# A change to a kernel

A Trainium2 kernel in Tile for eight cores. Each change is traced through the code before it is run; then its result is given, and at the end why.

## The inputs

From the reference program:

~~~python
kernel_name = 'mk_flamingo_gated_d1_seqx_r4_173103'
~~~

The reference program's inputs, by name, type and shape, before any split over the cores:

~~~text
x: bfloat16 [32, 112, 256]
ctx_1024: bfloat16 [32, 375, 256]
g_xattn: bfloat16 [1]
g_ffn: bfloat16 [1]
L0_xattn_Wq: bfloat16 [64, 256]
L0_xattn_bq: bfloat16 [64]
L0_xattn_Wk: bfloat16 [64, 256]
L0_xattn_bk: bfloat16 [64]
L0_xattn_Wv: bfloat16 [256, 256]
L0_xattn_bv: bfloat16 [256]
L0_ffn_Wr: bfloat16 [256, 8]
L0_ffn_norm_w: bfloat16 [8, 256]
L0_ffn_Wg: bfloat16 [8, 256, 512]
L0_ffn_Wu: bfloat16 [8, 256, 512]
L0_ffn_Wd: bfloat16 [8, 512, 256]
L0_ffn_f_norm: bfloat16 [256]
L0_ffn_fWg: bfloat16 [256, 128]
L0_ffn_fWu: bfloat16 [256, 128]
L0_ffn_fWd: bfloat16 [128, 256]
~~~

## The kernel

This version passes the check below.

~~~python
from concourse import mybir
import concourse.bass as bass
from concourse.replica_groups import get_cc_xor_peer_info
import ml_dtypes
import numpy as np
ACT = mybir.ActivationFunctionType
OP = mybir.AluOpType
AX = mybir.AxisListType
F32 = mybir.dt.float32
BF = mybir.dt.bfloat16
I32 = mybir.dt.int32
NB, S, D, SK, E, F = 4, 112, 256, 375, 8, 512
T = NB * S
KJ, KP = 3, 125
CAP = 1024.0
SLOTS = 16
LAG = 3
GROUPS = [list(range(8))]
def input_shard_spec():
    ax = ("core_a", "core_b", "hbm")
    return {"x": (ax, None, None), "ctx_1024": (ax, None, None)}
def _consts():
    b = np.zeros((128, 128 + 112 + 32 + 3 + 32 + 64), np.float32)
    b[:, :128] = np.eye(128)
    b[:112, 128:240] = np.triu(np.ones((112, 112)), 1)
    b[:32, 240:272] = np.tril(np.ones((32, 32)), -1)
    i = np.arange(32)
    b[:32, 272:275] = np.stack([i % 8, i // 8, i + 1], 1)
    b[:, 275:307] = 31 - np.arange(32)
    b[:, 307:371] = (np.arange(8)[None, :] < np.arange(8)[:, None]).astype(np.float32).reshape(-1)
    return b.astype(ml_dtypes.bfloat16)
def kernel(tc, ins, outs):
    nc = tc.nc
    out = outs[0]
    pid = nc.gpsimd.partition_id()
    v, a, g, t, sy = nc.vector, nc.scalar, nc.gpsimd, nc.tensor, nc.sync
    cb_np = _consts()
    cb_d = nc.inline_tensor(cb_np, name="cbf")
    with tc.sbuf_pool(name="c", bufs=1) as cp, tc.sbuf_pool(name="w", bufs=2) as wp, tc.psum_pool(
        name="ps", bufs=1
    ) as pp:
        def psA(shape, dt=F32):
            return pp.tile(shape, dt, tag="A", bufs=2, name="psA")
        def psB(shape, dt=F32):
            return pp.tile(shape, dt, tag="B", bufs=2, name="psB")
        def psT(shape, dt=BF):
            return pp.tile(shape, dt, tag="T", bufs=2, name="pT")
        def psTf(shape):
            return psT(shape, F32)
        xs = cp.tile([S, NB, D], BF, name="xs")
        cb = cp.tile([128, cb_np.shape[1]], BF, name="cb")
        ctx = cp.tile([KP, NB, KJ, D], BF, name="ctx")
        wqk = cp.tile([64, 2, D], BF, name="wqk")
        bqk = cp.tile([64, 2], BF, name="bqk")
        wv = cp.tile([128, 2, D], BF, name="wv")
        bvb = cp.tile([KP, D], BF, name="bvb")
        gg = cp.tile([128, 2], BF, name="gg")
        wr = cp.tile([128, 2, E], BF, name="wr")
        nw9 = cp.tile([9, D], BF, name="nw9")
        fg = cp.tile([128, 2, 128], BF, name="fg")
        fu = cp.tile([128, 2, 128], BF, name="fu")
        fd = cp.tile([128, D], BF, name="fd")
        def load_ctx(b):
            sy.dma_start(out=ctx[:, b], in_=ins["ctx_1024"][b].rearrange("(p j) d -> p j d", j=KJ))
        sy.dma_start(out=xs[:], in_=ins["x"][:].rearrange("b s d -> s b d"))
        a.dma_start(out=cb[:], in_=cb_d[:, :])
        load_ctx(0)
        a.dma_start(out=wqk[:, 1, :], in_=ins["L0_xattn_Wk"][:, :])
        sy.dma_start(out=wqk[:, 0, :], in_=ins["L0_xattn_Wq"][:, :])
        load_ctx(1)
        g.dma_start(out=gg[:, 0:1], in_=ins["g_xattn"][:].partition_broadcast(128))
        g.dma_start(out=bqk[:, 1:2], in_=ins["L0_xattn_bk"][:].unsqueeze(1))
        g.dma_start(out=bqk[:, 0:1], in_=ins["L0_xattn_bq"][:].unsqueeze(1))
        load_ctx(2)
        load_ctx(3)
        g.dma_start(out=gg[:, 1:2], in_=ins["g_ffn"][:].partition_broadcast(128))
        wgu = cp.tile([128, E, 2048], BF, name="wgu")
        wd = cp.tile([128, E, 1024], BF, name="wd")
        wgu5 = wgu[:].rearrange("p e (k g f) -> p e k g f", k=2, g=2)
        sides = [
            lambda: sy.dma_start(out=wv[:], in_=ins["L0_xattn_Wv"][:].rearrange("(k p) d -> p k d", p=128)),
            lambda: sy.dma_start(out=bvb[:], in_=ins["L0_xattn_bv"][:].partition_broadcast(KP)),
            lambda: sy.dma_start(out=nw9[0:8, :], in_=ins["L0_ffn_norm_w"][:, :]),
            lambda: sy.dma_start(out=nw9[8:9, :], in_=ins["L0_ffn_f_norm"][:].unsqueeze(0)),
            lambda: sy.dma_start(out=wr[:], in_=ins["L0_ffn_Wr"][:].rearrange("(p k) e -> p k e", k=2)),
            lambda: sy.dma_start(out=fg[:], in_=ins["L0_ffn_fWg"][:].rearrange("(p k) f -> p k f", k=2)),
            lambda: sy.dma_start(out=fu[:], in_=ins["L0_ffn_fWu"][:].rearrange("(p k) f -> p k f", k=2)),
            lambda: sy.dma_start(out=fd[:], in_=ins["L0_ffn_fWd"][:, :]),
        ]
        for e in range(E):
            for gu, w in ((0, "Wg"), (1, "Wu")):
                if sides:
                    sides.pop(0)()
                sy.dma_start(out=wgu5[:, e, :, gu, :], in_=ins[f"L0_ffn_{w}"][e].rearrange("(p k) f -> p k f", k=2))
        for e in range(E):
            sy.dma_start(out=wd[:, e].rearrange("p (f d) -> p f d", f=4), in_=ins["L0_ffn_Wd"][e].rearrange("(k p) f -> p k f", p=128))
        ident = cb[:, 0:128]
        lt = cb[:S, 128:240]
        lt32 = cb[:32, 240:272]
        desc = cb[:32, 272:275]
        iota = cb[:32, 275:307]
        rlt = cb[:S, 307:371].rearrange("p (a b) -> p a b", a=8)
        ones = cp.tile([S, 128], BF, name="ones")
        pw = cp.tile([S, 2], F32, name="pw")
        ev = cp.tile([S, 2, 2], F32, name="ev")
        y = pp.tile([S, NB, D], F32, name="y")
        yflat = y[:].rearrange("p b d -> p (b d)")
        dm = cp.tile([128, 384], BF, name="dm")
        v.memset(dm[:], 0.0)
        v.memset(ones[:], 1.0)
        v.memset(pw[:], -0.5)
        for i, c in enumerate((1.0, 1.0 + 1e-6, 1e-5, 1e-11)):
            v.memset(ev[:, i // 2, i % 2 : i % 2 + 1], c)
        hot = cp.tile([1, 1], F32, name="hot")
        a.activation(hot[:], dm[0:1, 0:1], ACT.Sigmoid)
        def warm(n, src):
            w = src.shape[1]
            for _ in range(n):
                t.matmul(y[:, 0, 0:w], lhsT=dm[:, 0:S], rhs=src, start=True, stop=True, skip_group_check=True)
        def zero(q):
            t.matmul(yflat[:, q * 512 : (q + 1) * 512], lhsT=dm[:, 0:S], rhs=dm[:, 0:1].to_broadcast([128, 512]), start=True, stop=False, skip_group_check=True)
        def pad():
            t.matmul(y[:, 1, 0:256], lhsT=dm[:, 0:S], rhs=dm[:, 128:384], start=False, stop=False, skip_group_check=True)
        warm(16, dm[:, 128:384])
        with tc.manual_schedule(engines={mybir.EngineType.PE, mybir.EngineType.Activation, mybir.EngineType.DVE, mybir.EngineType.Pool}):
            st = cp.tile([S, NB, 6], F32, name="st")
            mv = cp.tile([S, NB, 2], F32, name="mv")
            rs = cp.tile([S, NB], F32, name="rs")
            xn = cp.tile([S, NB, D], BF, name="xn")
            wqkT = cp.tile([128, 2, 2, 64], BF, name="wqkT")
            ctxT = cp.tile([128, NB, 2, SK], BF, name="ctxT")
            kT = cp.tile([64, NB, SK], BF, name="kT")
            bqf = cp.tile([64, 2], F32, name="bqf")
            xnT = cp.tile([128, 2, T], BF, name="xnT")
            qT = cp.tile([64, T], BF, name="qT")
            tg = cp.tile([128, 2], F32, name="tg")
            wvT = cp.tile([128, 2, D], BF, name="wvT")
            nwT = cp.tile([128, 2, 9], F32, name="nwT")
            sg = cp.tile([KP, NB, KJ, S], BF, name="sg")
            sgs = cp.tile([KP, NB, S], BF, name="sgs")
            uT = cp.tile([128, NB, 2, S], BF, name="uT")
            x1 = cp.tile([S, NB, D], F32, name="x1")
            st2 = cp.tile([S, NB, 6], F32, name="st2")
            mv2 = cp.tile([S, NB, 2], F32, name="mv2")
            sc = cp.tile([S, NB, 2], F32, name="sc")
            h = cp.tile([S, NB, D], BF, name="h")
            hT = cp.tile([128, 2, NB, S], BF, name="hT")
            hf = cp.tile([128, 2, NB, S], BF, name="hf")
            L = cp.tile([S, NB, E], F32, name="L")
            ir = cp.tile([S, NB], F32, name="ir")
            hb = cp.tile([S, NB], F32, name="hb")
            m8 = cp.tile([S, NB, 8], F32, name="m8")
            def ctx_t(b, ps, copy):
                pt = ps([128, 2, KJ, 126], BF)
                for k in range(2):
                    for j in range(KJ):
                        t.transpose(pt[:, k, j, 0:KP], ctx[:, b, j, k * 128 : (k + 1) * 128], ident[:KP, :KP])
                copy(ctxT[:, b].rearrange("p k (j c) -> p k j c", j=KJ), pt[:, :, :, 0:KP])
            def kproj(b, ps, e=None):
                pk = ps([64, SK])
                for k in range(2):
                    t.matmul(pk[:], lhsT=wqkT[:, 1, k, :], rhs=ctxT[:, b, k, :], start=k == 0, stop=k == 1)
                if e is v:
                    v.tensor_scalar(kT[:, b, :], pk[:], bqf[:, 1:2], None, OP.add)
                else:
                    a.activation(kT[:, b, :], pk[:], ACT.Identity, bias=bqf[:, 1:2])
            for q in (0, 2):
                for b in (q, q + 1):
                    v.bn_stats(st[:, b], xs[:, b])
                for b in (q, q + 1):
                    v.bn_aggr(mv[:, b], st[:, b])
                v.tensor_scalar(rs[:, q : q + 2], mv[:, q : q + 2, 1], 1e-5, None, OP.add)
                g.tensor_tensor(rs[:, q : q + 2], rs[:, q : q + 2], pw[:], OP.pow)
                if q == 0:
                    g.tensor_copy(bqf[:], bqk[:])
            def xn_norm(q):
                for b in (q, q + 1):
                    v.tensor_scalar(xn[:, b], xs[:, b], mv[:, b, 0:1], rs[:, b : b + 1], OP.subtract, OP.mult)
            def xn_t(q, ps, copy):
                pt = ps([128, 2, 2 * S], BF)
                for b in range(2):
                    for k in range(2):
                        t.transpose(pt[:, k, b * S : (b + 1) * S], xn[:, q + b, k * 128 : (k + 1) * 128], ident[:S, :S])
                copy(xnT[:, :, q * S : (q + 2) * S], pt[:])
            def qproj(q, ps):
                pq = ps([64, 2 * S])
                r = slice(q * S, (q + 2) * S)
                for k in range(2):
                    t.matmul(pq[:], lhsT=wqkT[:, 0, k, :], rhs=xnT[:, k, r], start=k == 0, stop=k == 1)
                if q:
                    a.activation(qT[:, r], pq[:], ACT.Identity, bias=bqf[:, 0:1])
                else:
                    v.tensor_scalar(qT[:, r], pq[:], bqf[:, 0:1], None, OP.add)
            def scores(b):
                pz = (psA if b % 2 else psB)([KP, KJ, S])
                for j in range(KJ):
                    t.matmul(pz[:, j, :], lhsT=kT[:, b, j * KP : (j + 1) * KP], rhs=qT[:, b * S : (b + 1) * S], start=True, stop=True, skip_group_check=True)
                a.activation(sg[:, b], pz[:], ACT.Sigmoid, scale=0.125)
                g.tensor_tensor(sgs[:, b], sg[:, b, 0], sg[:, b, 1], OP.add)
                g.tensor_tensor(sgs[:, b], sgs[:, b], sg[:, b, 2], OP.add)
            ctx_t(0, psB, a.copy)
            pt = psT([128, 2, 2, 64])
            for i in (1, 0):
                for k in range(2):
                    t.transpose(pt[:, i, k, :], wqk[:, i, k * 128 : (k + 1) * 128], ident[:64, :64])
            v.tensor_copy(wqkT[:], pt[:])
            xn_norm(0)
            warm(2, dm[:, 128:384])
            ctx_t(1, psA, v.tensor_copy)
            xn_t(0, psB, v.tensor_copy)
            xn_norm(2)
            kproj(0, psTf)
            ctx_t(2, psA, v.tensor_copy)
            qproj(0, psB)
            xn_t(2, psT, a.copy)
            ctx_t(3, psT, v.tensor_copy)
            scores(0)
            a.activation(tg[:], gg[:], ACT.Tanh)
            g.tensor_scalar(bvb[:], bvb[:], tg[:KP, 0:1], None, OP.mult)
            kproj(1, psA)
            qproj(2, psTf)
            kproj(2, psTf, v)
            scores(1)
            px = []
            def attend(b):
                pu = psT([128, 2, S], F32)
                for k in range(2):
                    for j in range(KJ):
                        t.matmul(pu[:, k, :], lhsT=ctx[:, b, j, k * 128 : (k + 1) * 128], rhs=sg[:, b, j, :], start=(k == 0 and j == 0), stop=j == KJ - 1, skip_group_check=True)
                if b < 2:
                    v.tensor_scalar(uT[:, b], pu[:], tg[:, 0:1], None, OP.mult)
                else:
                    a.activation(uT[:, b], pu[:], ACT.Copy, scale=tg[:, 0:1])
            def project(b):
                p = (psA if b % 2 else psB)([S, D])
                px.append(p)
                t.matmul(p[:], lhsT=ident[:S, :S], rhs=xs[:, b], start=True, stop=False)
                t.matmul(p[:], lhsT=sgs[:, b], rhs=bvb[:], start=False, stop=False)
                for k in range(2):
                    t.matmul(p[:], lhsT=uT[:, b, k, :], rhs=wvT[:, k, :], start=False, stop=k == 1)
            def stats(b):
                v.bn_stats(st2[:, b], px[b][:])
                v.bn_aggr(mv2[:, b], st2[:, b])
                v.scalar_tensor_tensor(sc[:, b], ev[:, 0], mv2[:, b, 1:2], ev[:, 1], OP.mult, OP.add)
                g.tensor_tensor(sc[:, b], sc[:, b], pw[:], OP.pow)
            def norm(b):
                if b < 2:
                    v.scalar_tensor_tensor(hb[:, b : b + 1], mv2[:, b, 0:1], -1.0, sc[:, b, 1:2], OP.mult, OP.mult)
                    a.activation(h[:, b], px[b][:], ACT.Identity, scale=sc[:, b, 1:2], bias=hb[:, b : b + 1])
                else:
                    v.tensor_scalar(h[:, b], px[b][:], mv2[:, b, 0:1], sc[:, b, 1:2], OP.subtract, OP.mult)
            def turn(lo, hi, copy):
                p = psT([128, 2, hi - lo, S])
                for b in range(lo, hi):
                    if b > lo:
                        zero(0)
                        zero(1)
                    for k in range(2):
                        t.transpose(p[:, k, b - lo, :], h[:, b].rearrange("p (d k) -> p k d", k=2)[:, k], ident[:S, :S])
                copy(hT[:, :, lo:hi], p[:])
            kproj(3, psA, v)
            scores(2)
            attend(0)
            pt = psT([128, 2, D])
            for k in range(2):
                for o in range(2):
                    t.transpose(pt[:, k, o * 128 : (o + 1) * 128], wv[:, o, k * 128 : (k + 1) * 128], ident[:])
            v.tensor_copy(wvT[:], pt[:])
            scores(3)
            attend(1)
            project(0)
            attend(2)
            project(1)
            stats(0)
            attend(3)
            project(2)
            stats(1)
            project(3)
            norm(0)
            stats(2)
            norm(1)
            stats(3)
            zero(0)
            pt = psT([128, 2, 10])
            for k in range(2):
                t.transpose(pt[:, k, 0:9], nw9[:].rearrange("p (d k) -> p k d", k=2)[:, k], ident[:9, :9])
            v.tensor_copy(nwT[:], pt[:, :, 0:9])
            norm(2)
            turn(0, 2, a.copy)
            zero(0)
            zero(1)
            a.copy(x1[:, 0], px[0][:])
            a.copy(x1[:, 1], px[1][:])
            norm(3)
            def fall_h(q):
                for k in range(2):
                    v.tensor_scalar(hf[:, k, q : q + 2], hT[:, k, q : q + 2], nwT[:, k, 8:9], None, OP.mult)
            fall_h(0)
            turn(2, 3, a.copy)
            v.reciprocal(ir[:], sc[:, :, 1])
            v.tensor_tensor(ir[:], sc[:, :, 0], ir[:], OP.mult)
            zero(0)
            zero(1)
            a.copy(x1[:, 2], px[2][:])
            a.copy(x1[:, 3], px[3][:])
            pfg = psA([128, T])
            pfu = psB([128, T])
            def fall_gu(i):
                for k in range(2):
                    t.matmul((pfg, pfu)[i][:], lhsT=(fg, fu)[i][:, k, :], rhs=hf[:, k].rearrange("p b s -> p (b s)"), start=k == 0, stop=k == 1)
            pl = psT([S, NB, E], F32)
            turn(3, 4, v.tensor_copy)
            for b in range(NB):
                if b == NB - 1:
                    zero(0)
                for k in range(2):
                    t.matmul(pl[:, b], lhsT=hT[:, k, b, :], rhs=wr[:, k, :], start=k == 0, stop=k == 1, skip_group_check=True)
            fall_h(2)
            pad()
            fall_gu(0)
            fall_gu(1)
            v.tensor_tensor(L[:], pl[:], ir[:].unsqueeze(2).to_broadcast([S, NB, E]), OP.mult)
            for b in range(NB):
                v.max(m8[:, b], L[:, b])
            mask = cp.tile([S, NB, E], BF, name="mask")
            dl = cp.tile([S, NB, E], F32, name="dl")
            s1 = cp.tile([S, NB, E], F32, name="s1")
            s2 = cp.tile([S, NB, E], F32, name="s2")
            sm = cp.tile([S, NB], F32, name="sm")
            wz = cp.tile([S, 33], F32, name="wz")
            wt = wz[:, 1:33].rearrange("p (b e) -> p b e", b=NB)
            ws = cp.tile([S, NB], F32, name="ws")
            fl = cp.tile([32, 2], F32, name="fl")
            flb = cp.tile([32, 1], BF, name="flb")
            oh = cp.tile([32, 32], BF, name="oh")
            mine = cp.tile([128, E], F32, name="mine")
            every = cp.tile([128, 8, E], F32, name="every")
            loc = cp.tile([S, NB, E], F32, name="loc")
            par = cp.tile([1, 32, 3], I32, name="par")
            cnt = cp.tile([1, 1], I32, name="cnt")
            why = "the list holds only constants of desc, and zeros"
            def load_v(s):
                _, (er, br, wc) = nc.values_load_multi_w_load_instructions(s, engines=[mybir.EngineType.DVE], min_val=0, max_val=32, skip_runtime_bounds_check_because=why)
                er = nc.s_assert_within(er, 0, E - 1, skip_runtime_bounds_check_because=why)
                br = nc.s_assert_within(br, 0, NB - 1, skip_runtime_bounds_check_because=why)
                return er, br, wc
            def load_t(s):
                _, (ep, bp) = nc.values_load_multi_w_load_instructions(s, engines=[mybir.EngineType.PE], min_val=0, max_val=7, skip_runtime_bounds_check_because=why)
                return ep, nc.s_assert_within(bp, 0, NB - 1, skip_runtime_bounds_check_because=why)
            v.tensor_tensor(mask[:], L[:], m8[:, :, 1:2].to_broadcast([S, NB, E]), OP.is_ge)
            v.tensor_tensor(dl[:], L[:], m8[:, :, 0:1].to_broadcast([S, NB, E]), OP.subtract)
            a.activation(s1[:], dl[:], ACT.Sigmoid)
            a.activation(s2[:], dl[:], ACT.Sigmoid, scale=-1.0)
            pc = psT([32, 1], F32)
            t.matmul(pc[:], lhsT=mask[:].rearrange("p b e -> p (b e)"), rhs=ones[:, 0:1], start=True, stop=True)
            ptt = psT([128, E], F32)
            for b in range(NB):
                t.matmul(ptt[:], lhsT=ones[:], rhs=mask[:, b, :], start=b == 0, stop=b == NB - 1)
            v.tensor_scalar(flb[:], pc[:], 0.5, None, OP.is_ge)
            v.tensor_copy(fl[:, 0:1], flb[:])
            pad()
            pc = psT([32, 1], F32)
            t.matmul(pc[:], lhsT=lt32, rhs=flb[:], start=True, stop=True)
            v.tensor_copy(mine[:], ptt[:])
            v.tensor_copy(fl[:, 1:2], pc[:])
            v.tensor_scalar(oh[:], iota, fl[:, 1:2], fl[:, 0:1], OP.is_equal, OP.mult)
            pcn = psB([S, NB, E])
            t.matmul(pcn[:].rearrange("p b e -> p (b e)"), lhsT=lt, rhs=mask[:].rearrange("p b e -> p (b e)"), start=True, stop=False, skip_group_check=True)
            for b in range(NB - 1):
                n = NB - 1 - b
                t.matmul(pcn[:, b + 1 :, :], lhsT=ones[:, :S], rhs=mask[:, b : b + 1, :].to_broadcast([S, n, E]), start=False, stop=b == NB - 2, skip_group_check=True)
            with tc.collective(replica_groups=GROUPS, shared_outs=[every[:]], sems=1, stream="cnt") as cc:
                inc = cc.remote_dma_broadcast_einops(every[:], mine[:], remote_sem=cc.sems[0], repeat="R p f -> S p R f")
                cc.wait_inc(cc.sems[0], inc, acquire=[every[:]])
            a.copy(loc[:], pcn[:])
            zero(1)
            pc = psT([1, 4, 32], F32)
            for q in range(3):
                t.matmul(pc[:, q, :], lhsT=desc[:, q : q + 1], rhs=oh[:], start=True, stop=True, skip_group_check=True)
            t.matmul(pc[:, 3, 0:1], lhsT=flb[:], rhs=ones[:32, 0:1], start=True, stop=True, skip_group_check=True)
            v.tensor_copy(par[:].rearrange("p s q -> p q s"), pc[:, 0:3, :])
            pad()
            pad()
            def load_four(e):
                four = par[0:1, 32 - SLOTS : 36 - SLOTS, 0:3].rearrange("p s q -> p (s q)")
                _, r = nc.values_load_multi_w_load_instructions(four, engines=[e], min_val=0, max_val=32, skip_runtime_bounds_check_because=why)
                return [(nc.s_assert_within(r[q], 0, E - 1, skip_runtime_bounds_check_because=why), nc.s_assert_within(r[q + 1], 0, NB - 1, skip_runtime_bounds_check_because=why), r[q + 2]) for q in (0, 3, 6, 9)]
            first_t = load_four(mybir.EngineType.PE)
            first = load_four(mybir.EngineType.DVE)
            t.matmul(yflat[:, 0:32], lhsT=dm[:, 0:S], rhs=wgu[:, :, 0:2048:512], start=True, stop=False, skip_group_check=True)
            live = {}
            def scale(u):
                er, br, wc = first[u] if u < 4 else load_v(par[0:1, 32 - SLOTS + u, 0:3])
                hs = wp.tile([128, 2, S], BF, name="hs", bufs=3)
                scaled(er, br, hs)
                live[u] = wc, hs
            def scaled(er, br, hs):
                for k in range(2):
                    i = v.tensor_scalar(hs[:, k, :], hT[:, k, bass.ds(br, 1), :].rearrange("p b s -> p (b s)"), nwT[:, k, bass.ds(er, 1)], None, OP.mult)
                return i
            scale(0)
            scale(1)
            v.reciprocal(s2[:], s2[:])
            v.tensor_tensor(s1[:], s1[:], s2[:], OP.mult)
            v.tensor_copy(cnt[:], pc[:, 3, 0:1])
            v.memset(wz[:, 0:1], 0.0)
            v.tensor_reduce(sm[:], s1[:], AX.X, OP.add)
            v.tensor_tensor(s1[:], s1[:], mask[:], OP.mult)
            v.reciprocal(sm[:], sm[:])
            v.tensor_tensor(wt, s1[:], sm[:].unsqueeze(2).to_broadcast([S, NB, E]), OP.mult)
            v.tensor_reduce(ws[:], wt, AX.X, OP.add)
            def prepare(b):
                g.tensor_scalar(pre[:, b], x1[:, b], cA[:, b : b + 1], cB[:, b : b + 1], OP.mult, OP.add)
                g.tensor_scalar(fb[:, b], fb[:, b], ko[:, b : b + 1], None, OP.mult)
                g.tensor_tensor(pre[:, b], fb[:, b], pre[:, b], OP.add)
            def finish(b):
                v.scalar_tensor_tensor(ot[:S, b], y[:, b], kg[:, b : b + 1], pre[:, b], OP.mult, OP.add)
                for arm in tc.SwitchCoreId([mybir.EngineType.Pool], n=128):
                    r = arm.logical % 8
                    if r:
                        to = get_cc_xor_peer_info(arm.logical, r)
                        cc.remote_dma(all_o[b][:, r], ot[:, b], remote_sem=cc.sems[b], pid=to.peer_pid, routing_id=to.peer_routing_id, dma_engine_mask=to.peer_dma_mask)
                    else:
                        if b == 0:
                            cc.wait_entry_barrier(synchronizes=[])
                        total = sum(get_cc_xor_peer_info(arm.logical ^ q, q).peer_dma_mask.bit_count() for q in range(1, 8))
                        cc.wait_inc(cc.sems[b], total, acquire=[all_o[b][:]])
                sy.dma_start(out=out[b], in_=ot[:S, b])
                sy.dma_start(out=out[:, :, :].rearrange("(r b) s d -> b s r d", b=NB)[b, :, 1:8], in_=all_o[b][:S, 1:8])
            gf = cp.tile([128, T], BF, name="gf")
            uf = cp.tile([128, T], BF, name="uf")
            af = cp.tile([128, NB, S], BF, name="af")
            a.activation(gf[:], pfg[:], ACT.Gelu)
            a.copy(uf[:], pfu[:])
            g.tensor_tensor(af[:].rearrange("p b s -> p (b s)"), gf[:], uf[:], OP.mult)
            pre = cp.tile([S, NB, D], F32, name="pre")
            ot = cp.tile([128, NB, D], BF, name="ot")
            g.memset(ot[96:128], 0.0)
            all_o = [cp.tile([128, 8, D], BF, name=f"all_o{b}") for b in range(NB)]
            for b in range(NB):
                for r in range(1, 8):
                    g.memset(all_o[b][:, r], 0.0)
            ko = cp.tile([S, NB], F32, name="ko")
            kg = cp.tile([S, NB], F32, name="kg")
            cA = cp.tile([S, NB], F32, name="cA")
            cB = cp.tile([S, NB], F32, name="cB")
            def coefficients():
                rl = cp.tile([S, 8], F32, name="rl")
                g.tensor_copy(rl[:].unsqueeze(1), rlt[:, bass.ds(pid, 1), :])
                bs = cp.tile([S, E, 8], F32, name="bs")
                g.tensor_tensor(bs[:], every[:S].rearrange("p r e -> p e r"), rl[:].unsqueeze(1).to_broadcast([S, E, 8]), OP.mult)
                for n in (4, 2, 1):
                    g.tensor_tensor(bs[:, :, 0:n], bs[:, :, 0:n], bs[:, :, n : 2 * n], OP.add)
                g.tensor_tensor(loc[:], loc[:], bs[:, :, 0].unsqueeze(1).to_broadcast([S, NB, E]), OP.add)
                g.tensor_scalar(loc[:], loc[:], CAP, None, OP.is_ge)
                g.tensor_tensor(loc[:], loc[:], mask[:], OP.mult)
                for n in (4, 2, 1):
                    g.tensor_tensor(loc[:, :, 0:n], loc[:, :, 0:n], loc[:, :, n : 2 * n], OP.add)
                g.tensor_scalar(ko[:], loc[:, :, 0], 0.5, tg[:S, 1:2], OP.is_ge, OP.mult)
                g.tensor_scalar(kg[:], ko[:], tg[:S, 1:2], -1.0, OP.subtract, OP.mult)
                g.tensor_tensor(cA[:], kg[:], ws[:], OP.mult)
                g.tensor_scalar(cA[:], cA[:], tg[:S, 1:2], None, OP.add)
                g.tensor_tensor(cA[:], cA[:], sc[:, :, 0], OP.mult)
                g.tensor_tensor(cB[:], cA[:], mv2[:, :, 0], OP.mult)
                g.tensor_scalar(cB[:], cB[:], -1.0, None, OP.mult)
                g.tensor_scalar(cA[:], cA[:], 1.0, None, OP.add)
            fb = cp.tile([S, NB, D], BF, name="fb")
            def fall_down(q):
                pf = psT([S, 2, D], F32)
                for b in (q, q + 1):
                    t.matmul(pf[:, b - q], lhsT=af[:, b, :], rhs=fd[:], start=True, stop=True, skip_group_check=True)
                a.copy(fb[:, q : q + 2], pf[:])
                for b in (q, q + 1):
                    prepare(b)
            def more():
                nblk = nc.values_load(cnt[0:1, 0:1], min_val=0, max_val=32, skip_runtime_bounds_check_because=why)
                x = tc.alloc_semaphore("more")
                pg, pu, pt = psA([S, F]), psB([S, F]), psT([128, 4, S])
                hs, gt, at, aT = (wp.tile(sh, BF, name=n + "m", bufs=1) for n, sh in (("hs", [128, 2, S]), ("gt", [S, F]), ("at", [S, 4, 128]), ("aT", [128, 4, S])))
                ends = (mybir.EngineType.PE, mybir.EngineType.Activation, mybir.EngineType.DVE)
                with tc.If(nblk > SLOTS):
                    with tc.tile_critical(name="more"):
                        with nc.Fori(SLOTS, nblk, engines=ends) as i:
                            i = nc.s_assert_within(i, SLOTS, 31, skip_runtime_bounds_check_because=why)
                            c = (i - SLOTS) * 6
                            er, br, wc = load_v(par[0:1, bass.ds(31 - i, 1), 0:3])
                            ep, bp = load_t(par[0:1, bass.ds(31 - i, 1), 0:2])
                            v.wait_ge(x, c)
                            scaled(er, br, hs).then_inc(x, 1)
                            t.wait_ge(x, c + 1)
                            for gu, dst in ((0, pg), (1, pu)):
                                for k in range(2):
                                    mm = t.matmul(dst[:], lhsT=hs[:, k, :], rhs=wgu[:, bass.ds(ep, 1), (k * 2 + gu) * F : (k * 2 + gu + 1) * F], start=k == 0, stop=k == 1)
                            mm.then_inc(x, 1)
                            a.wait_ge(x, c + 2)
                            a.activation(gt[:], pg[:], ACT.Gelu).then_inc(x, 1)
                            v.wait_ge(x, c + 3)
                            v.scalar_tensor_tensor(at[:].rearrange("p f c -> p (f c)"), gt[:], wz[:, bass.ds(wc, 1)], pu[:], OP.mult, OP.mult).then_inc(x, 1)
                            t.wait_ge(x, c + 4)
                            for f in range(4):
                                mm = t.transpose(pt[:, f, :], at[:, f, :], ident[:S, :S])
                            mm.then_inc(x, 1)
                            a.wait_ge(x, c + 5)
                            a.copy(aT[:], pt[:]).then_inc(x, 1)
                            t.wait_ge(x, c + 6)
                            for f in range(4):
                                t.matmul(y[:, bass.ds(bp, 1), :], lhsT=aT[:, f, :], rhs=wd[:, bass.ds(ep, 1), f * D : (f + 1) * D], start=False, stop=False, skip_group_check=True)
            def blocks():
                ends = [SLOTS - 7, SLOTS - 5, SLOTS - 3]
                done = [0]
                def downs(s):
                    for _ in range(2):
                        if LAG <= s and done[0] <= s - 2:
                            ep, bp, aT = live[done[0]]
                            for f in range(4):
                                t.matmul(y[:, bass.ds(bp, 1), :], lhsT=aT[:, f, :], rhs=wd[:, bass.ds(ep, 1), f * D : (f + 1) * D], start=False, stop=False, skip_group_check=True)
                            if done[0] in ends[:2]:
                                finish(ends.index(done[0]))
                            done[0] += 1
                def turns(s):
                    if 0 <= s - 1 < SLOTS:
                        ep, bp, at = live[s - 1]
                        pt = psT([128, 4, S])
                        aT = wp.tile([128, 4, S], BF, name="aT", bufs=LAG + 2)
                        n = 1 if s < SLOTS else 2
                        for i in range(n):
                            if i:
                                pt = psT([128, 4, S])
                            c = slice(i * 4 // n, (i + 1) * 4 // n)
                            for f in range(4)[c]:
                                t.transpose(pt[:, f, :], at[:, f, :], ident[:S, :S])
                            a.copy(aT[:, c], pt[:, c])
                        live[s - 1] = ep, bp, aT
                    downs(s)
                following = first_t[0][:2]
                for s in range(SLOTS + 2):
                    if 1 < s + 1 < SLOTS:
                        scale(s + 1)
                    if s < SLOTS:
                        wc, hs = live[s]
                        ep, bp = following
                        pg = psA([S, F])
                        pu = psB([S, F])
                        for gu, dst in ((0, pg), (1, pu)):
                            for k in range(2):
                                t.matmul(dst[:], lhsT=hs[:, k, :], rhs=wgu[:, bass.ds(ep, 1), (k * 2 + gu) * F : (k * 2 + gu + 1) * F], start=k == 0, stop=k == 1)
                        if s < 3:
                            following = first_t[s + 1][:2]
                        elif s + 1 < SLOTS:
                            following = load_t(par[0:1, 33 - SLOTS + s, 0:2])
                        gt = wp.tile([S, F], BF, name="gt", bufs=3)
                        at = wp.tile([S, 4, 128], BF, name="at", bufs=3)
                        n = 1 if s < SLOTS - 1 else 2
                        for i in range(n):
                            c = slice(i * F // n, (i + 1) * F // n)
                            a.activation(gt[:, c], pg[:, c], ACT.Gelu)
                            v.scalar_tensor_tensor(at[:].rearrange("p f c -> p (f c)")[:, c], gt[:, c], wz[:, bass.ds(wc, 1)], pu[:, c], OP.mult, OP.mult)
                        live[s] = ep, bp, at
                    turns(s)
                    if s == SLOTS - 1:
                        finish(NB - 2)
                    if s in (4, 5):
                        fall_down(2 * s - 8)
                    if s == 6:
                        more()
            coefficients()
            with tc.collective(replica_groups=GROUPS, shared_outs=[o[:] for o in all_o], sems=NB, stream="out") as cc:
                blocks()
                finish(NB - 1)
~~~

## The check

Each version is built for the chip and then run in the instruction-level simulator with its race detector on. The run must end, and the outputs must be finite and agree with the reference within bounds. A version can fail by a data race, a semaphore race, a deadlock, NaN or inf, wrong values, a read of memory that it has not written, or a refusal by the build. The simulator fills memory that was never written with NaN and refuses most reads of bytes that still belong to an earlier tile. Tile gives a tile its slot at its first write; tiles of one tag take their slots in the order in which the code first writes them, while other ready work may be reordered; a deadlock over slots is found when the kernel is built.

## Change 1, to the kernel above

~~~diff
--- before.py
+++ after.py
@@ -13,7 +13,7 @@
 T = NB * S
 KJ, KP = 3, 125
 CAP = 1024.0
-SLOTS = 16
+SLOTS = 8
 LAG = 3
 GROUPS = [list(range(8))]
 def input_shard_spec():
@@ -386,6 +386,7 @@
                 _, r = nc.values_load_multi_w_load_instructions(four, engines=[e], min_val=0, max_val=32, skip_runtime_bounds_check_because=why)
                 return [(nc.s_assert_within(r[q], 0, E - 1, skip_runtime_bounds_check_because=why), nc.s_assert_within(r[q + 1], 0, NB - 1, skip_runtime_bounds_check_because=why), r[q + 2]) for q in (0, 3, 6, 9)]
             first_t = load_four(mybir.EngineType.PE)
+            v.reciprocal(s2[:], s2[:])
             first = load_four(mybir.EngineType.DVE)
             t.matmul(yflat[:, 0:32], lhsT=dm[:, 0:S], rhs=wgu[:, :, 0:2048:512], start=True, stop=False, skip_group_check=True)
             live = {}
@@ -400,7 +401,6 @@
                 return i
             scale(0)
             scale(1)
-            v.reciprocal(s2[:], s2[:])
             v.tensor_tensor(s1[:], s1[:], s2[:], OP.mult)
             v.tensor_copy(cnt[:], pc[:, 3, 0:1])
             v.memset(wz[:, 0:1], 0.0)
@@ -561,7 +561,7 @@
                         finish(NB - 2)
                     if s in (4, 5):
                         fall_down(2 * s - 8)
-                    if s == 6:
+                    if s == 0:
                         more()
             coefficients()
             with tc.collective(replica_groups=GROUPS, shared_outs=[o[:] for o in all_o], sems=NB, stream="out") as cc:
~~~

### Trace

1. The hunks:
- `SLOTS = 8` moves `par` indices in `load_four`, `scale` and `following`, the bounds of `more`, the trip count of `blocks`, `ends`, and the step of `finish(NB - 2)`.
- `v.reciprocal(s2[:], s2[:])` moves up, before the DVE register loads. It touches `s2` only.
- `more()` moves from step 6 to step 0. It touches tags A, B and T, the `bufs=1` tiles of `wp`, semaphore `x`, and `y`.

2. Does the list still cover every block? `lt32` counts active blocks with a higher index, and `iota` is 31 minus the column, so rank r lands at `par[31 - r]`. Slot u reads `par[24 + u]`, which is rank 7 - u: slot 0 has rank 7, slot 4 reads `par[28]` (rank 3), slot 7 rank 0. `following` at s = 3 reads `par[33 - 8 + 3]` = `par[28]`, which matches slot 4. `load_four` takes 24..27. `more` runs i = 8..nblk-1 over `par[31 - i]`, indices 23 down to 0. Coverage is complete and disjoint.

3. Are the batch ends right? `ends = [1, 3, 5]`. Each batch has at least two active experts, since the mask keeps the top two. Batch 3 therefore holds ranks 0 and 1 (slots 7, 6), and batches 2, 1, 0 end no later than slots 5, 3, 1. Blocks in `more` come in program order before any `finish`. The sums in `y` are complete by these ends.

4. Reciprocal hunk: `s2` is written by `a.activation(s2[:], dl[:], ACT.Sigmoid, scale=-1.0)` earlier, and the only later reader is `v.tensor_tensor(s1[:], s1[:], s2[:], OP.mult)`. Operands are unchanged SBUF fp32. Closed by that reader still following.

5. `more()` at s = 0. It reads `cnt`, `wz`, `hT`, `nwT`, `par`; `v.tensor_copy(cnt[:], pc[:, 3, 0:1])` and the write of `wt` both stand before `blocks()`. Its tag A and B tiles follow those of slot 0, whose Gelu and `scalar_tensor_tensor` are issued before `more()`, so the earlier tiles have all their readers ahead. Per trip `x` rises by 6: trip i = 8 waits 0..6, i = 9 starts at 6, i = 31 starts at 138. PE's last wait is c + 6, after the copy's sixth increment, and the next trip's DVE wait is that same value. Closed.

6. Is `y` ready for `start=False` at s = 0? `y` spans two banks: batches 0 and 1, then 2 and 3. The `yflat[:, 0:32]` matmul with `start=True` clears bank 0's bits and writes zero to 32 columns. By the Trainium skill on PSUM, a later matmul without `first_mm` overwrites where the bit is clear and adds where it is set, so the first product lands properly. Bank 1 was zeroed by `zero(1)`. Both precede `blocks()`.

7. Walk `downs` by hand with `LAG = 3`. For s = 0..2 nothing runs. At s = 3: `done[0]` = 0 ≤ 1, down of slot 0, then done = 1. Second pass: 1 ≤ 1, down of slot 1, and 1 is in `ends[:2]`, so `finish(0)` is called at s = 3. At s = 4: slot 2 only. At s = 5: slot 3, so `finish(1)`. At s = 7: `finish(2)`. After the loop: `finish(3)`.

8. What does `finish(0)` read? `v.scalar_tensor_tensor(ot[:S, b], y[:, b], kg[:, b : b + 1], pre[:, b], OP.mult, OP.add)`. `kg` comes from `coefficients()`, called before. `pre[:, 0]` is written only in `prepare(0)`, and `prepare` is called only by `fall_down`, under `if s in (4, 5): fall_down(2 * s - 8)`. `fall_down(0)` thus appears at s = 4, after `turns(4)`, while the read appears at s = 3. Does anything else fill `pre`? It is created by `cp.tile([S, NB, D], F32, name="pre")` with no memset; the Pool memsets cover `ot[96:128]` and `all_o` only. With 16 slots `finish(0)` fell at done = 9, s = 11, behind both `fall_down` calls. Now the read precedes every write of `pre` in program order. Dependencies follow that order, so the later write would be ordered after the read rather than before it.

9. The other finishes: `finish(1)` at s = 5 follows `fall_down(0)` at s = 4, which prepares batches 0 and 1. `finish(2)` at s = 7 and `finish(3)` follow `fall_down(2)` at s = 5. Only batch 0 is affected.

10. Weighing: list coverage, accumulation bits and the semaphore of `more` hold. The read of `pre[:, 0]` before its first write is certain on every schedule, since no earlier instruction writes that tile. The unwritten read comes before any NaN in `out` could be compared, so the forecast is a failure as a read of memory never written, with NaN as the lesser alternative label.

Verdict before the run: it reads memory that it has not written, or goes out of bounds (chance of passing: 3 in 100).

### Result

The version read memory that it had not written, or went out of bounds.

~~~text
concourse.bass_interp.WorkerFailure: Worker process crashed during simulation: 1 (exit code 1), 2 (exit code 1), 3 (exit code 1), 4 (exit code 1), 5 (exit code 1), 6 (exit code 1), 7 (exit code 1), 8 (exit code 1)
Worker 1 raised RuntimeError: Attempt to read data for sbuf tensor pre_609 (id: 73) accessed memory that's uninitialized
(The other workers' errors are in this exception's `raised`, and on stderr.)
~~~

## Trying a fix

Step 8 found this fault: the never-written sbuf tensor `pre_609` in Worker 1's message is `pre`, read by `finish(0)` at s = 3, before `fall_down(0)` at s = 4. `SLOTS = 8` set it off. Both `fall_down` calls must precede s = 3; steps 1 and 2 keep the early finish.

~~~diff
--- before.py
+++ after.py
@@ -560,6 +560,6 @@
                     if s == SLOTS - 1:
                         finish(NB - 2)
-                    if s in (4, 5):
-                        fall_down(2 * s - 8)
+                    if s in (1, 2):
+                        fall_down(2 * s - 2)
                     if s == 0:
                         more()
~~~

The calls become `fall_down(0)` and `fall_down(2)`, so all four batches of `pre` are written before `finish(0)`. Their tag T tiles still have one copy each as reader, and `af`, `ko`, `cA` and `cB` are written earlier without waiting for later work, so no slot cycle appears. The remaining risk is a fault in the loop of `more`, which now starts at rank 8, or in the output exchange, which the first failure may have hidden. Chance of passing: 86 in 100.

The patched version passed the check.

The run confirms that batch 0 of `pre` is now written before it is read, on the check's inputs; the patched version was not run on a chip. The patch cures the fault and keeps all hunks, none of them tested alone. "Both `fall_down` calls must precede s = 3" is false: `fall_down(2)` at s = 5 already preceded `finish(2)` at s = 7. By the code, moving only `fall_down(0)` would also remove the read (not run).

## Why change 1 failed

The deciding rule is Tile's: dependencies follow program order, so a write of `pre` that stands after the read is ordered behind it and cannot supply its data. With 16 slots `ends[0]` was 9 and `finish(0)` came at s = 11, behind both `fall_down` calls; that distance was the protection. On a chip. The read would not stop the kernel; it would add whatever bytes lay in `pre[:, 0]` to batch 0 of the output, so harm is expected (not run).

The trace in hindsight. The forecast was right, by the real cause. Steps 7 and 8 decided it and hold: the hand run of `downs` put `finish(0)` at s = 3, and the search for writers of `pre` found none before s = 4. The numbers recount: s = 5 takes slot 3, s = 7 takes slot 5, and the start value 138 for i = 31 is (31 - 8) * 6. The patched version keeps eight slots and `more()` at s = 0 and passes, which supports steps 2 to 6 for the check's inputs only.

To carry over. When a change shortens an unrolled loop whose epilogue steps are computed from its length, rerun every call keyed to a fixed step number and check that each part of a tile is still written before it is first read.
